# A change to a kernel

A Trainium2 kernel in raw Bass for eight cores. Each change is traced through the code before it is run; then its result is given, and at the end why.

## The inputs

From the reference program:

~~~python
kernel_name = 'mk_xattn_seq_d2_seqx_r8_3f70e7'
~~~

The reference program's inputs, by name, type and shape, before any split over the cores:

~~~text
x: float32 [32, 64, 256]
ctx_1024: float32 [32, 64, 128]
pos_1xS: int32 [1, 64]
mask_BxS_ik0: int32 [32, 64]
L0_xattn_W_mem: float32 [256, 128]
L0_xattn_W_gate: float32 [256, 512]
L0_xattn_b_gate: float32 [256]
L0_xattn_norm_w: float32 [256]
L1_xattn_ln_in_w: float32 [256]
L1_xattn_ln_post_attn_w: float32 [256]
L1_xattn_ln_post_cross_w: float32 [256]
L1_xattn_v_qkv: float32 [256, 768]
L1_xattn_l_qkv: float32 [256, 768]
L1_xattn_v_dense: float32 [256, 256]
L1_xattn_l_dense: float32 [256, 256]
L1_xattn_cq_w: float32 [256, 128]
L1_xattn_ckv_w: float32 [128, 256]
L1_xattn_cdense_w: float32 [128, 256]
L1_xattn_v_gate: float32 [256, 688]
L1_xattn_v_up: float32 [256, 688]
L1_xattn_v_down: float32 [688, 256]
L1_xattn_l_gate: float32 [256, 688]
L1_xattn_l_up: float32 [256, 688]
L1_xattn_l_down: float32 [688, 256]
~~~

## The kernel

This version passes the check below. Parts that the changes do not touch are left out, as marked.

~~~python
from contextlib import ExitStack
import concourse.bass as bass
from concourse import mybir
F32 = mybir.dt.float32
F32R = mybir.dt.float32r
I32 = mybir.dt.int32
ALU = mybir.AluOpType
ACT = mybir.ActivationFunctionType
AX_X = mybir.AxisListType.X
P = 128
B, S, D, C = 32, 64, 256, 128
CORES = 8
TOK = B * S // CORES
NT = TOK // P
KD = D // P
E = 2
HEADS = 16
HD, CHD = D // HEADS, C // HEADS
PAIRS = HEADS // 2
INNER = 688
# ... lines 21 to 26 stand in the diff
MASKED = -1e30
VB, CVB = 2 * HD + 2, 2 * CHD + 2
GU = 2 * INNER
QKV = 3 * D
STAGE = 8 * P
RING = 5
EPS_COL = D
AT_LN = P + S + 8
AT_TRIG = AT_LN + 3 * KD
# ... lines 36 to 38 left out
def build_program(nc, a, out):
    with ExitStack() as ctx:
        def sb(name, shape, dt=F32):
            return ctx.enter_context(nc.sbuf_tensor(name, shape, dt))
        def sem(name):
            return ctx.enter_context(nc.semaphore(name))
        def sems(name, n):
            return [sem(f"{name}{k}") for k in range(n)]
        qkv_hi, qkv_lo = sb("qkv_hi", [P, KD, E, QKV], F32R), sb("qkv_lo", [P, KD, E, QKV], F32R)
        gu_hi, gu_lo = sb("gu_hi", [P, KD * E * GU], F32R), sb("gu_lo", [P, KD * E * GU], F32R)
        down_hi, down_lo = sb("down_hi", [P, UNITS, E * D], F32R), sb("down_lo", [P, UNITS, E * D], F32R)
        stage = sb("stage", [P, RING, STAGE])
        w_late = sb("w_late", [P, 2 * C + KD * C + 2 * D])
        fixed = sb("fixed", [P, FIXED])
        dense_hi, dense_lo = sb("dense_hi", [P, KD, E * D], F32R), sb("dense_lo", [P, KD, E * D], F32R)
        with (nc.sbuf_tensor("xw", [P, KD * C + KD * TOK + TOK], F32) as xw,
              nc.sbuf_tensor("w_gate_x", [P, KD * D], F32) as w_gate_x,
              nc.sbuf_tensor("w_l0", [P, 2 * C + KD * D + 2 * D], F32) as w_l0,
              nc.sbuf_tensor("q0", [P, TOK], F32) as q0,
              nc.sbuf_tensor("p0", [P, 2, P], F32) as p0,
              nc.sbuf_tensor("am", [P, TOK], F32) as am,
              nc.sbuf_tensor("b_hi", [1, D], F32R) as b_hi,
              nc.sbuf_tensor("b_lo", [1, D], F32R) as b_lo,
              nc.sbuf_tensor("norm0", [P, D], F32) as norm0):
            pass
        h = sb("h", [P, NT, INNER])
        h_hi, h_lo = sb("h_hi", [P, UNITS, TOK], F32R), sb("h_lo", [P, UNITS, TOK], F32R)
        t_hi, t_lo = sb("t_hi", [P, KD, E, TOK], F32R), sb("t_lo", [P, KD, E, TOK], F32R)
        f = sb("f", [P, NT, D + 1])
        res = sb("res", [P, NT, D + 1])
        sm = sb("sm", [P, NT, 2, 512])
        v_tok = sb("v_tok", [P, NT, D])
        q_t = sb("q_t", [P, NT, 2, P])
        kblk = sb("kblk", [P, NT, 2, 2, P])
        vblk = sb("vblk", [P, NT, 2, PAIRS, VB])
        ckblk = sb("ckblk", [P, 4, TOK])
        cvblk = sb("cvblk", [P, NT, 2, PAIRS, CVB])
        ctx_n = sb("ctx_n", [P, NT, D])
        ctx_hi, ctx_lo = sb("ctx_hi", [P, NT, KD, P], F32R), sb("ctx_lo", [P, NT, KD, P], F32R)
        mi_hi, mi_lo = sb("mi_hi", [P, NT, D], F32R), sb("mi_lo", [P, NT, D], F32R)
        x2_t = sb("x2_t", [P, NT, KD, P])
        cq_t = sb("cq_t", [P, NT, P])
        cctx_n = sb("cctx_n", [P, NT, C])
        cctx_t = sb("cctx_t", [P, NT, P])
        y = sb("y", [P, NT, D])
        diag = sb("diag", [P, NT, E, P], F32R)
        ident, causal, consts = fixed[:, 0:P], fixed[:, P:P + S], fixed[:, P + S:P + S + 8]
# ... lines 86 to 88 left out
        mask_in = fixed[:, AT_MASK:AT_MASK + 2 * NT].bitcast(I32).rearrange("p (n t) -> p n t", n=2)
# ... lines 90 to 93 left out
        mask_is1, pick, pick_half = sb("mask_is1", [P, 2, NT]), sb("pick", [P, E, NT]), sb("pick_half", [P, E, NT])
        pos_f, pos_neg = sb("pos_f", [S, S]), sb("pos_neg", [S, S])
        onehot = sb("onehot", [S, 2, S])
        trig, trig_s = sb("trig", [P, 2, HD]), sb("trig_s", [P, NT, 2, HD])
        top0, sum0 = sb("top0", [P, NT]), sb("sum0", [P, 2, NT])
        top = sb("top", [P, NT, 2, 8], F32R)
        inv = sb("inv", [P, NT, PAIRS, 2])
        mean_sq, rms = sb("mean_sq", [P, 4, NT]), sb("rms", [P, 4, NT])
        both, minus_half = sb("both", [P, NT]), sb("minus_half", [P, 1])
        idle = sb("idle", [P, 2 * P], F32R)
        ps = ctx.enter_context(nc.psum_tensor("ps", [P, 8, 512], F32))
# ... lines 105 to 109 left out
        w_ctx = w_l0[:, at_ctx:]
# ... lines 111 to 113 left out
        def SC(t, c):
            return 4 * t + c
        def G(t):
            return 4 * t + 2
        def H(t):
            return 4 * t + 3
        def strip_bank(t, j):
            return (SC(t, 0), SC(t, 1), G(t), H(t))[j]
        def half_banks(t, c):
            return ps[:, strip_bank(t, 2 * c):strip_bank(t, 2 * c) + 2, 0:2 * P]
        def part_bank(t, j):
            return (SC(t, 0), SC(t, 1), G(t))[j]
        def turned_bank(t, j):
            return (H(t), SC(t, 0), SC(t, 1))[j]
        GM, TRIG, XT, Q0 = SC(0, 1), SC(0, 1), SC(1, 1), H(1)
# ... lines 129 to 136 stand in the diff
            width = 2 * PARTS[j]
            at = KD * E * 2 * WIDE * j + (k * E + e) * width
            return w[:, at:at + width]
        chunks = [(a["w_qkv"][k, e], P, QKV, qkv_hi[:, k, e], qkv_lo[:, k, e]) for k in range(KD) for e in range(E)]
        DENSE_CHUNK = len(chunks)
        chunks += [(a["w_dense"], P, KD * E * D, dense_hi[:, :, :].rearrange("p k n -> p (k n)"),
                    dense_lo[:, :, :].rearrange("p k n -> p (k n)"))]
        GU_CHUNK = len(chunks)
        for j, width in enumerate(PARTS):
          for k in range(KD):
            at = KD * E * 2 * WIDE * j + k * E * 2 * width
            cols = slice(at, at + E * 2 * width)
            chunks.append((a["w_gu"][:, cols], P, cols.stop - cols.start, gu_hi[:, cols], gu_lo[:, cols]))
        DOWN_CHUNK = len(chunks)
        dh, dl = (w[:, 0:FULL].rearrange("p n c -> p (n c)") for w in (down_hi, down_lo))
# ... lines 152 to 158 stand in the diff
            return h[:, t, j * WIDE:j * WIDE + PARTS[j]]
        def part_count(t, j):
            return t * len(PARTS) + j + 1
# ... lines 162 to 171 stand in the diff
            sem(n) for n in "xw_in fixed_in gate_m_in c_tok_in gate_x_in b_in norm_in late_in".split())
        stored = sem("stored")
        raw_in, w_hi_r, w_lo_r = (sems(n, RING) for n in "raw_in w_hi_r w_lo_r".split())
        zeroed, filled, scale_r, cq_w_r = sem("zeroed"), sem("filled"), sem("scale_r"), sem("cq_w_r")
        pos_done, trig_mm, trig_r, gm_mm, gm_r = (sem(n) for n in "pos_done trig_mm trig_r gm_mm gm_r".split())
        mask_set, is1, pick_v, picks, half_r, diag_r = (
            sem(n) for n in "mask_set is1 pick_v picks half_r diag_r".split())
        ck_mm, ck_r, cv_r = sem("ck_mm"), sem("ck_r"), sem("cv_r")
# ... lines 180 to 187 stand in the diff
        trigs_r, rope_parts, q_rope, k_rope, qt_mm, kt_mm, qt_r, kb_r = (
            sem(n) for n in "trigs_r rope_parts q_rope k_rope qt_mm kt_mm qt_r kb_r".split())
        s_mm, top_r, low_r, exp_r, pt_mm, pt_r = (sems(n, 2) for n in "s_mm top_r low_r exp_r pt_mm pt_r".split())
        pv_mm, inv_r, ctx_r = sems("pv_mm", 2), sems("inv_r", 2), sems("ctx_r", 2)
        ctxt_mm, ctx_hi_r, ctx_lo_r, dense_mm, x2_v, x2_r = (
            sem(n) for n in "ctxt_mm ctx_hi_r ctx_lo_r dense_mm x2_v x2_r".split())
        x2t_mm, x2t_r, cq_mm, cq_r = sem("x2t_mm"), sem("x2t_r"), sem("cq_mm"), sem("cq_r")
        cctxt_mm, cctxt_r, cd_mm, x3_r = sem("cctxt_mm"), sem("cctxt_r"), sem("cd_mm"), sem("x3_r")
        mi_r, mi_hi_r, mi_lo_r, mit_hi_mm, mit_lo_mm, mit_hi_r, mit_lo_r = (
            sem(n) for n in "mi_r mi_hi_r mi_lo_r mit_hi_mm mit_lo_mm mit_hi_r mit_lo_r".split())
        gu_mm, ht_mm, th_r, tg_r, h_r, h_hi_r, h_lo_r, down_mm, y_v, y_r = (
            sem(n) for n in "gu_mm ht_mm th_r tg_r h_r h_hi_r h_lo_r down_mm y_v y_r".split())
# ... lines 200 to 203 left out
        def _(sp):
            def load_chunk(n):
                src, rows, cols = chunks[n][:3]
                if n >= RING:
                    sp.wait_ge(w_lo_r[n % RING], turn(n - RING))
                sp.dma_start(stage[0:rows, n % RING, 0:cols], src).then_inc(raw_in[n % RING], 16)
# ... lines 210 to 214 left out
            sp.dma_start(b_row[:, :], a["b_gate"]).then_inc(b_in, 16)
# ... lines 216 to 221 left out
            for n in range(4, len(chunks)):
                load_chunk(n)
            for t in range(NT):
                sp.wait_ge(y_r, t + 1)
                sp.dma_start(out[t], y[:, t, :]).then_inc(stored, 16)
            sp.wait_ge(stored, 16 * NT)
        @block.scalar
        def _(act):
            def copy(out_, in_, scale=1.0):
                return act.activation(out_, in_, ACT.Copy, scale=scale)
            def split_chunk(n):
                _, rows, cols, hi, _ = chunks[n]
                act.wait_ge(raw_in[n % RING], 16 * turn(n))
                copy(hi, stage[0:rows, n % RING, 0:cols]).then_inc(w_hi_r[n % RING], 1)
# ... lines 236 to 238 left out
            def mean_square(n, t, x, width):
                act.activation(squares(n, t)[:, 0:width], x[:, t, 0:width],
                               ACT.Square, scale=float(D) ** -0.5,
                               accum_out=mean_sq[:, n, t:t + 1]).then_inc(sq_r[n], 1)
            def ck_blocks():
                act.wait_ge(ck_mm, 1)
                for m in range(4):
                    last = copy(ckblk[:, m, :], ps[:, CK, 0:TOK], consts[:, 2 + m:3 + m])
                last.then_inc(ck_r, 1)
            def q0_out(t):
                act.wait_ge(q0_mm, 1)
                copy(q0[:, tile(t)], ps[:, Q0, tile(t)], float(D) ** -0.5).then_inc(q0_r, 1)
            def bias_high():
                act.wait_ge(b_in, 16)
                copy(b_hi[:, :], b_row[:, :]).then_inc(b_hi_r, 1)
# ... lines 254 to 257 left out
            def gm_out():
                act.wait_ge(gm_mm, 1)
                copy(w_ctx[:, D:2 * D], ps[:, GM, 0:D]).then_inc(gm_r, 1)
            def p0_t_out(t):
                act.wait_ge(p0t_mm, t + 1)
                r = slice(64 * t, 64 * t + 64)
                copy(p0[r, 1, :], ps[r, SC(t, 0), 0:P]).then_inc(p0t_r, 1)
            def am_out(t):
                act.wait_ge(am_mm, t + 1)
                copy(am[:, tile(t)], ps[:, H(t), 0:P]).then_inc(am_r, 1)
            def trig_out():
                act.wait_ge(trig_mm, 1)
                copy(trig[:, :, :], ps[:, TRIG, 0:2 * HD]).then_inc(trig_r, 1)
            def mask_tables():
# ... lines 272 to 274 left out
                copy(causal_r[:, :], causal).then_inc(mask_set, 1)
            def diagonals(t):
                act.wait_ge(picks, 1)
                for e in range(E):
                    last = copy(diag[:, t, e, :], ident, pick[:, e, t:t + 1])
                last.then_inc(diag_r, 1)
            def gate(t):
                act.wait_ge(mcz_mm, t + 1)
                act.activation(f[:, t, 0:D], ps[:, G(t), D:2 * D], ACT.Tanh, scale=0.5).then_inc(tanh_r, 1)
            def squares_f(t):
                act.wait_ge(fused, t + 1)
                mean_square(0, t, f, D + 1)
            def squares_g(t):
                act.wait_ge(g_r, t + 1)
                mean_square(1, t, res, D)
            def split_ft(t):
                act.wait_ge(ft_mm, t + 1)
                act.wait_ge(scale_r, 1)
                for k in range(KD):
                    copy(t_hi[:, k, :, tile(t)], ps[:, H(t), k * E * P:(k + 1) * E * P].rearrange("p (e n) -> p e n", e=E),
                         qkv_scale[:, k:k + 1]).then_inc(ft_hi, 1)
            def trig_scale(t):
                act.wait_ge(rms_r[1], t + 1)
                if t == 0:
                    act.wait_ge(trig_r, 1)
                copy(trig_s[:, t], trig[:, :, :], rms[:, 1, t:t + 1]).then_inc(trigs_r, 1)
            def residual(t):
                act.wait_ge(rms_r[0], t + 1)
                copy(res[:, t, 0:D], res[:, t, 0:D], rms[:, 0, t:t + 1]).then_inc(x1_r, 1)
            def values_out(t):
                act.wait_ge(v_mm, t + 1)
                act.wait_ge(rms_r[1], t + 1)
                copy(v_tok[:, t, :], ps[:, H(t), 0:D], rms[:, 1, t:t + 1]).then_inc(v_r, 1)
            def fill_vblk(t):
                act.wait_ge(v_r, t + 1)
                v = v_tok[:, t, :].rearrange("p (h e c) -> p h e c", h=PAIRS, e=2)
                for b in range(2):
                    for e in range(2):
                        last = copy(vblk[64 * e:64 * e + 64, t, b, :, e * HD:(e + 1) * HD], v[64 * b:64 * b + 64, :, e, :])
                last.then_inc(vb_r, 1)
            def q_out(t):
                act.wait_ge(qt_mm, t + 1)
                copy(q_t[:, t, :, :], ps[:, G(t), 0:2 * P]).then_inc(qt_r, 1)
# ... lines 318 to 323 left out
            def probs_t_out(t, k, c):
                act.wait_ge(pt_mm[k], 2 * t + c + 1)
                copy(sm[:, t, c, :], ps[:, SC(t, c), :]).then_inc(pt_r[k], 1)
            def ctx_t_out(t):
                act.wait_ge(ctxt_mm, t + 1)
                copy(ctx_hi[:, t], ps[:, G(t), 0:D].rearrange("p (k n) -> p k n", k=KD)).then_inc(ctx_hi_r, 1)
            def squares_x2(t):
                act.wait_ge(x2_r, t + 1)
                mean_square(2, t, res, D + 1)
            def x2_t_out(t):
                act.wait_ge(x2t_mm, t + 1)
                copy(x2_t[:, t], ps[:, G(t), 0:D]).then_inc(x2t_r, 1)
            def cq_out(t):
                act.wait_ge(cq_mm, t + 1)
                copy(cq_t[:, t, :], ps[:, G(t), 2 * P:3 * P], float(CHD) ** -0.5).then_inc(cq_r, 1)
            def cctx_t_out(t):
                act.wait_ge(cctxt_mm, t + 1)
                copy(cctx_t[:, t, :], ps[:, G(t), 3 * P:4 * P]).then_inc(cctxt_r, 1)
            def squares_x3(t):
                act.wait_ge(x3_r, t + 1)
                mean_square(3, t, res, D + 1)
            def mi_high(t):
                act.wait_ge(mi_r, t + 1)
                act.wait_ge(rms_r[3], t + 1)
                copy(mi_hi[:, t, :], f[:, t, 0:D], rms[:, 3, t:t + 1]).then_inc(mi_hi_r, 1)
            def mi_high_out(t):
                act.wait_ge(mit_hi_mm, t + 1)
                copy(t_hi[:, :, :, tile(t)], ps[:, G(t), :].rearrange("p (k e n) -> p k e n", k=KD, e=E)
                     ).then_inc(mit_hi_r, 1)
            def tanh_part(t, j):
                act.wait_ge(gu_mm, part_count(t, j))
# ... lines 355 to 363 stand in the diff
            bias_high()
            exp0(0)
            exp0(1)
            diagonals(0)
            diagonals(1)
            gm_out()
            p0_t_out(0)
            p0_t_out(1)
            am_out(0)
# ... lines 373 to 452 left out
        def _(dve):
            def split_hi(n):
                _, rows, cols, hi, _ = chunks[n]
                dve.wait_ge(raw_in[n % RING], 16 * turn(n))
                dve.tensor_copy(hi, stage[0:rows, n % RING, 0:cols]).then_inc(w_hi_r[n % RING], 1)
            def split_lo(n):
                _, rows, cols, hi, lo = chunks[n]
                dve.wait_ge(w_hi_r[n % RING], turn(n))
                dve.tensor_tensor(lo, stage[0:rows, n % RING, 0:cols], f32(hi), ALU.subtract).then_inc(w_lo_r[n % RING], 1)
            def lo_part(out_, full, hi_part):
                return dve.tensor_tensor(out_, full, f32(hi_part), ALU.subtract)
            def weighted_sum(out_, in0, factor, in1):
                return dve.scalar_tensor_tensor(out=out_, in0=in0, scalar=factor, in1=in1, op0=ALU.mult, op1=ALU.add)
            def idle_zeros():
                dve.memset(f32(idle[:, :]), 0.0).then_inc(idle_set, 1)
            def fixed_columns():
                for x in (f, res):
# ... lines 470 to 477 left out
            def less_top0(t):
                src, p, highest = ps[:, SC(t, 0), 0:S], p0[:, 0, t * S:(t + 1) * S], top0[:, t:t + 1]
# ... lines 480 to 501 left out
            def picks_half():
                dve.wait_ge(picks, 1)
                dve.tensor_scalar(pick_half[:, :, :], pick[:, :, :], 0.5, None, ALU.mult).then_inc(half_r, 1)
            def bias_low():
                dve.wait_ge(b_hi_r, 1)
                lo_part(b_lo[:, :], b_row[:, :], b_hi[:, :]).then_inc(b_lo_r, 1)
# ... lines 508 to 510 left out
                dve.wait_ge(pos_done, 1)
                dve.tensor_scalar(pos_neg[:, :], pos_f[:, :], 0.0, float(S), ALU.is_lt, ALU.mult).then_inc(pos_done, 1)
                dve.wait_ge(pos_done, 2)
                dve.tensor_tensor(pos_f[:, :], pos_f[:, :], pos_neg[:, :], ALU.add).then_inc(pos_done, 1)
                dve.wait_ge(pos_done, 3)
                dve.tensor_scalar(pos_f[:, :], pos_f[:, :], 0.0, float(S - 1), ALU.max, ALU.min).then_inc(pos_done, 1)
                dve.wait_ge(pos_done, 4)
                dve.tensor_scalar(onehot[:, :, :], pos_f[:, :].unsqueeze(1).to_broadcast([S, 2, S]),
                                  consts[0:S, 7:8], None, ALU.is_equal).then_inc(pos_done, 1)
# ... lines 520 to 526 stand in the diff
                weighted_sum(x, x, 0.5, ps[:, XT, t * D:(t + 1) * D]).then_inc(fused, 1)
            def weigh(t):
                dve.wait_ge(fused, t + 1)
                dve.wait_ge(norm_in, 16)
                dve.tensor_tensor(res[:, t, 0:D], f[:, t, 0:D], norm0[:, :], ALU.mult).then_inc(g_r, 1)
            def split_ft(t):
                dve.wait_ge(ft_hi, KD * (t + 1))
                for k in range(KD):
                    dve.scalar_tensor_tensor(
                        out=t_lo[:, k, :, tile(t)], in0=ps[:, H(t), k * E * P:(k + 1) * E * P].rearrange("p (e n) -> p e n", e=E),
                        scalar=qkv_scale[:, k:k + 1], in1=f32(t_hi[:, k, :, tile(t)]), op0=ALU.mult, op1=ALU.subtract
                    ).then_inc(ft_lo, 1)
            def rotary(t, part):
                dve.wait_ge(trigs_r, t + 1)
                dve.wait_ge(qk_mm, t + 1)
                cols = slice(part * D, (part + 1) * D)
                ra, rb, qk = sm[:, t, 0, cols], ps[:, SC(t, part), 0:D], ps[:, G(t), cols]
# ... lines 544 to 553 left out
            def k_out(t):
                dve.wait_ge(kt_mm, t + 1)
                k = ps[:, H(t), D:2 * D].rearrange("p (m n) -> p m n", m=2)
# ... lines 557 to 562 left out
            def context(t, k):
                width, block_, to = ((HD, VB, ctx_n), (CHD, CVB, cctx_n))[k]
                dve.wait_ge(pv_mm[k], t + 1)
                pv = ps[:, H(t), 0:PAIRS * block_].rearrange("p (h c) -> p h c", c=block_)
                dve.reciprocal(inv[:, t, :, :], pv[:, :, 2 * width:block_]).then_inc(inv_r[k], 1)
                dve.wait_ge(inv_r[k], t + 1)
                to = to[:, t, :].rearrange("p (h e c) -> p h e c", h=PAIRS, e=2)
                for e in range(2):
                    last = dve.tensor_tensor(to[:, :, e, :], pv[:, :, e * width:(e + 1) * width],
                                             inv[:, t, :, e:e + 1].to_broadcast([P, PAIRS, width]), ALU.mult)
                last.then_inc(ctx_r[k], 1)
            def cv_blocks():
                dve.wait_ge(ck_mm, 1)
                cv = ps[:, CV, 0:TOK].rearrange("p (t h e c) -> p t h e c", t=NT, h=PAIRS, e=2)
# ... lines 577 to 581 left out
            def ctx_t_low(t):
                dve.wait_ge(ctx_hi_r, t + 1)
                lo_part(ctx_lo[:, t], ps[:, G(t), 0:D].rearrange("p (k n) -> p k n", k=KD), ctx_hi[:, t]).then_inc(ctx_lo_r, 1)
            def add_dense(t):
# ... lines 586 to 588 left out
                weighted_sum(res[:, t, 0:D], ps[:, H(t), 0:D], pick[:, 0, t:t + 1], res[:, t, 0:D]).then_inc(x2_v, 1)
                dve.wait_ge(x2_v, t + 1)
                weighted_sum(res[:, t, 0:D], ps[:, H(t), D:2 * D], pick[:, 1, t:t + 1], res[:, t, 0:D]).then_inc(x2_r, 1)
            def x3_weigh(t):
                dve.wait_ge(x3_r, t + 1)
                dve.wait_ge(late_in, 16)
                dve.tensor_tensor(f[:, t, 0:D], res[:, t, 0:D], ln_mlp, ALU.mult).then_inc(mi_r, 1)
            def add_cross(t):
                dve.wait_ge(cd_mm, t + 1)
                dve.tensor_tensor(res[:, t, 0:D], ps[:, H(t), 0:D], res[:, t, 0:D], ALU.add).then_inc(x3_r, 1)
# ... lines 599 to 602 left out
            def mi_low_out(t):
                dve.wait_ge(mit_lo_mm, t + 1)
                dve.tensor_copy(t_lo[:, :, :, tile(t)], ps[:, H(t), :].rearrange("p (k e n) -> p k e n", k=KD, e=E)
                                ).then_inc(mit_lo_r, 1)
            def mlp(t, j):
                x, width, bank = h_part(t, j), PARTS[j], ps[:, part_bank(t, j), :]
                dve.wait_ge(th_r, part_count(t, j))
                dve.scalar_tensor_tensor(out=x, in0=x, scalar=1.0, in1=bank[:, 0:width],
                                         op0=ALU.add, op1=ALU.mult).then_inc(tg_r, 1)
                dve.wait_ge(tg_r, part_count(t, j))
# ... lines 613 to 630 stand in the diff
            ones_in_blocks()
            less_top0(0)
            mask_bits()
            pick_first()
            less_top0(1)
            shares0(0)
            pick_second()
            shares0(1)
# ... lines 639 to 697 left out
        def _(pool):
            def split_lo(n):
                _, rows, cols, hi, lo = chunks[n]
                pool.wait_ge(w_hi_r[n % RING], turn(n))
                pool.tensor_tensor(lo, stage[0:rows, n % RING, 0:cols], f32(hi), ALU.subtract).then_inc(w_lo_r[n % RING], 1)
# ... lines 703 to 752 left out
        def _(pe):
            def mm(o, lhs, rhs, start=True, stop=True):
                return pe.matmul(o, lhs, rhs, start=start, stop=stop, skip_group_check=True)
            def product(o, lh, ll, rh, rl, start=False, stop=False):
                mm(o, lh, rh, start, False)
                mm(o, lh, rl, False, False)
                return mm(o, ll, rh, False, stop)
            def keep_warm(n, bank):
                for _ in range(n):
                    mm(ps[:, bank, 0:2 * P], idle[:, 0:P], idle[:, :])
            def idle_product(bank):
                mm(ps[:, bank, 0:2 * P], idle[:, 0:P], idle[:, :])
            def warm_start():
                idle_product(H(0))
            def warm_gate():
                pe.wait_ge(p0t_r, 1)
                idle_product(SC(0, 0))
            def warm_keys(t):
                pe.wait_ge(v_r, t + 1)
                idle_product(H(t))
            def warm_half(t, k):
                pe.wait_ge(exp_r[k], 2 * t + 1)
                idle_product(SC(t, 1))
            def warm_probs(t, k):
                pe.wait_ge(exp_r[k], 2 * t + 2)
                idle_product(G(t))
            def warm_dense(t):
                pe.wait_ge(ctx_lo_r, t + 1)
                idle_product(G(t))
            def warm_cross(t):
                pe.wait_ge(x2_r, t + 1)
                idle_product(H(t))
            def warm_norm():
                pe.wait_ge(pt_r[1], 1)
                idle_product(SC(0, 0))
            def gate_bias(t):
                pe.wait_ge(zeroed, 2)
                pe.wait_ge(b_lo_r, 1)
                for part in (b_hi, b_lo):
                    mm(ps[:, G(t), D:2 * D], ones_row[:, :], part[:, :], False, False)
            def q0_product():
                pe.wait_ge(xw_in, 16)
                for k in range(KD):
                    last = mm(ps[:, Q0, 0:TOK], w_mem[:, k * C:(k + 1) * C], x_t[:, k, :], k == 0, k == KD - 1)
                last.then_inc(q0_mm, 1)
            def gm_product():
                pe.wait_ge(gate_m_in, 16)
                for k in range(KD):
                    last = mm(ps[:, GM, 0:D], w_mem[:, k * C:(k + 1) * C], w_gate_m[:, k * D:(k + 1) * D], k == 0, k == KD - 1)
                last.then_inc(gm_mm, 1)
            def trig_product():
                pe.wait_ge(pos_done, 5)
                pe.wait_ge(gm_r, 1)
                mm(ps[:, TRIG, 0:2 * HD], onehot[:, :, :], trig_tab).then_inc(trig_mm, 1)
            def gate_x(t, k):
                pe.wait_ge(gate_x_in, 16)
                z = ps[:, G(t), D:2 * D]
                mm(z, x_t[:, k, tile(t)], w_gate_x[:, k * D:(k + 1) * D], k == 0, False)
            def x_tokens():
                pe.wait_ge(xw_in, 16)
                pe.wait_ge(fixed_in, 16)
                for t in range(NT):
                    for k in range(KD):
                        at = (t * KD + k) * P
                        last = pe.transpose(ps[:, XT, at:at + P], x_t[:, k, tile(t)], ident)
                last.then_inc(xt_mm, 1)
            def scores0(t):
                pe.wait_ge(q0_r, t + 1)
                for b in range(2):
                    c = slice(t * P + b * S, t * P + (b + 1) * S)
                    last = mm(ps[64 * b:64 * b + 64, SC(t, 0), 0:S], q0[:, c], c_t[:, c])
                last.then_inc(sc0_mm, 1)
            def probs0_t(t):
                pe.wait_ge(p0_r, t + 1)
                pe.wait_ge(fixed_in, 16)
                r = slice(64 * t, 64 * t + 64)
                p = p0[:, 0, t * S:(t + 1) * S]
                if t == 0:
                    last = pe.transpose(ps[r, SC(t, 0), 0:P], p, ident)
                else:
                    last = mm(ps[r, SC(t, 0), 0:P], p, ident)
                last.then_inc(p0t_mm, 1)
            def attend0(t):
                pe.wait_ge(p0t_r, t + 1)
                pe.wait_ge(c_tok_in, 16)
                if t == NT - 1:
                    pe.wait_ge(q0_r, NT)
                r = slice(64 * t, 64 * t + 64)
                for b in range(2):
                    last = mm(ps[:, H(t), b * S:(b + 1) * S], c_tok[r, b, :], p0[r, 1, b * S:(b + 1) * S])
                last.then_inc(am_mm, 1)
            def context_gate(t):
# ... lines 845 to 851 stand in the diff
                mm(ps[:, CK, 0:TOK], w_ckv[:, 0:C], c_t)
                for t in range(NT):
                    last = mm(ps[:, CV, t * P:(t + 1) * P], c_t[:, tile(t)], w_ckv[:, C:2 * C])
                last.then_inc(ck_mm, 1)
            def fused_t(t):
                pe.wait_ge(fused, t + 1)
                pe.wait_ge(diag_r, t + 1)
                for k in range(KD):
                    last = mm(ps[:, H(t), k * E * P:(k + 1) * E * P], f[:, t, k * P:(k + 1) * P], f32(diag[:, t]))
                last.then_inc(ft_mm, 1)
            def qkv_high(t, k):
                pe.wait_ge(ft_hi, KD * t + k + 1)
                for e in range(E):
                    pe.wait_ge(w_lo_r[(k * E + e) % RING], turn(k * E + e))
                    mm(ps[:, G(t), :], t_hi[:, k, e, tile(t)], qkv_hi[:, k, e, 0:2 * D], k + e == 0, False)
                    mm(ps[:, G(t), :], t_hi[:, k, e, tile(t)], qkv_lo[:, k, e, 0:2 * D], False, False)
            def qkv_low(t):
                for k in range(KD):
                    pe.wait_ge(ft_lo, KD * t + k + 1)
                    for e in range(E):
                        last = mm(ps[:, G(t), :], t_lo[:, k, e, tile(t)], qkv_hi[:, k, e, 0:2 * D], False, k + e == KD + E - 2)
                last.then_inc(qk_mm, 1)
            def qkv_values(t):
                pe.wait_ge(ft_lo, KD * (t + 1))
                w = slice(2 * D, 3 * D)
                for k in range(KD):
                    for e in range(E):
                        pe.wait_ge(w_lo_r[(k * E + e) % RING], turn(k * E + e))
                        last = product(ps[:, H(t), 0:D], t_hi[:, k, e, tile(t)], t_lo[:, k, e, tile(t)], qkv_hi[:, k, e, w],
                                       qkv_lo[:, k, e, w], k + e == 0, k + e == KD + E - 2)
                last.then_inc(v_mm, 1)
            def mask(t, idle_products=0):
                if t == 0:
                    pe.wait_ge(mask_set, 1)
                    pe.wait_ge(am_r, 1)
                keep_warm(idle_products, SC(t, 0))
# ... lines 888 to 890 left out
            def causal_rows(t, c):
                for j in range(2 * c, 2 * c + 2):
                    mm(ps[:, strip_bank(t, j), 0:2 * P], ident_r[:, :],
                       causal_r[:, :].unsqueeze(1).to_broadcast([P, 4, S]), True, False)
            def keys_t(t, idle_products=0):
                pe.wait_ge(v_r, t + 1)
                keep_warm(idle_products, H(t))
                pe.wait_ge(k_rope, t + 1)
                for i in range(2, 4):
                    last = pe.transpose(ps[:, H(t), i * P:(i + 1) * P], sm[:, t, 0, i * P:(i + 1) * P], ident)
                last.then_inc(kt_mm, 1)
            def queries_t(t):
                pe.wait_ge(q_rope, t + 1)
                for i in range(2):
                    last = pe.transpose(ps[:, G(t), i * P:(i + 1) * P], sm[:, t, 0, i * P:(i + 1) * P], ident)
                last.then_inc(qt_mm, 1)
            def scores(t):
# ... lines 908 to 910 left out
                for m in range(2):
                    for j in range(4):
                        for b in range(2):
                            r, s = slice(32 * j, 32 * j + 32), slice(b * S, (b + 1) * S)
                            last = mm(ps[64 * b:64 * b + 64, strip_bank(t, j), m * P:(m + 1) * P], q_t[r, t, m, s],
# ... lines 916 to 918 left out
            def cross_scores(t):
# ... lines 920 to 922 left out
                for j in range(4):
                    for b in range(2):
                        r, s = slice(32 * j, 32 * j + 32), slice(b * S, (b + 1) * S)
                        last = mm(ps[64 * b:64 * b + 64, strip_bank(t, j), 0:2 * P], cq_t[r, t, s],
# ... lines 927 to 935 left out
            def probs_t(t, k, c):
                pe.wait_ge(exp_r[k], 2 * t + c + 1)
                for i in range(4):
                    last = pe.transpose(ps[:, SC(t, c), i * P:(i + 1) * P], sm[:, t, c, i * P:(i + 1) * P], ident)
                last.then_inc(pt_mm[k], 1)
            def values(t, k, c):
# ... lines 942 to 947 left out
                blocks, width = ((vblk, VB), (cvblk, CVB))[k]
                for h in range(PAIRS):
                    j, m = (h % 4, h // 4) if k == 0 else (h // 2, h % 2)
                    if j // 2 != c:
                        continue
                    at = j % 2 * 2 * P + m * P
                    for b in range(2):
                        last = mm(ps[64 * b:64 * b + 64, H(t), h * width:(h + 1) * width],
                                  sm[:, t, c, at + b * S:at + (b + 1) * S], blocks[:, t, b, h, :])
                if c == 1:
                    last.then_inc(pv_mm[k], 1)
            def context_t(t):
                pe.wait_ge(ctx_r[0], t + 1)
                for k in range(KD):
                    last = pe.transpose(ps[:, G(t), k * P:(k + 1) * P], ctx_n[:, t, k * P:(k + 1) * P], ident)
                last.then_inc(ctxt_mm, 1)
            def dense(t):
                pe.wait_ge(w_lo_r[DENSE_CHUNK % RING], turn(DENSE_CHUNK))
                pe.wait_ge(ctx_hi_r, t + 1)
                for k in range(KD):
                    mm(ps[:, H(t), :], ctx_hi[:, t, k, :], dense_hi[:, k, :], k == 0, False)
                    mm(ps[:, H(t), :], ctx_hi[:, t, k, :], dense_lo[:, k, :], False, False)
                pe.wait_ge(ctx_lo_r, t + 1)
                for k in range(KD):
                    last = mm(ps[:, H(t), :], ctx_lo[:, t, k, :], dense_hi[:, k, :], False, k == KD - 1)
                last.then_inc(dense_mm, 1)
            def cross_input_t(t):
                pe.wait_ge(x2_r, t + 1)
                for k in range(KD):
                    last = pe.transpose(ps[:, G(t), k * P:(k + 1) * P], res[:, t, k * P:(k + 1) * P], ident)
                last.then_inc(x2t_mm, 1)
            def cross_q(t):
                pe.wait_ge(x2t_r, t + 1)
                pe.wait_ge(cq_w_r, 1)
                for k in range(KD):
                    last = mm(ps[:, G(t), 2 * P:3 * P], w_cq[:, k * C:(k + 1) * C], x2_t[:, t, k, :], k == 0, k == KD - 1)
                last.then_inc(cq_mm, 1)
            def cross_context_t(t):
                pe.wait_ge(ctx_r[1], t + 1)
                pe.transpose(ps[:, G(t), 3 * P:4 * P], cctx_n[:, t, :], ident).then_inc(cctxt_mm, 1)
            def cross_dense(t):
                pe.wait_ge(cctxt_r, t + 1)
                mm(ps[:, H(t), 0:D], cctx_t[:, t, :], w_cdense).then_inc(cd_mm, 1)
            def mlp_input_t(t):
                pe.wait_ge(mi_hi_r, t + 1)
                for k in range(KD):
                    last = mm(ps[:, G(t), k * E * P:(k + 1) * E * P], mi_hi[:, t, k * P:(k + 1) * P], diag[:, t])
# ... lines 995 to 997 left out
                for k in range(KD):
                    last = mm(ps[:, H(t), k * E * P:(k + 1) * E * P], mi_lo[:, t, k * P:(k + 1) * P], diag[:, t])
                last.then_inc(mit_lo_mm, 1)
            def gate_up(t, j):
                pe.wait_ge(mit_hi_r, t + 1)
                o = ps[:, part_bank(t, j), 0:2 * PARTS[j]]
                for k in range(KD):
                    n = GU_CHUNK + KD * j + k
                    pe.wait_ge(w_lo_r[n % RING], turn(n))
                    for e in range(E):
                        mm(o, t_hi[:, k, e, tile(t)], gu_part(gu_hi, j, k, e), k + e == 0, False)
                        mm(o, t_hi[:, k, e, tile(t)], gu_part(gu_lo, j, k, e), False, False)
                pe.wait_ge(mit_lo_r, t + 1)
                for k in range(KD):
                    for e in range(E):
                        last = mm(o, t_lo[:, k, e, tile(t)], gu_part(gu_hi, j, k, e), False, k + e == KD + E - 2)
                last.then_inc(gu_mm, 1)
# ... lines 1015 to 1036 stand in the diff
            x_tokens()
            warm_start()
            warm_start()
            warm_start()
            warm_start()
            warm_start()
            warm_start()
            warm_start()
            warm_start()
# ... lines 1046 to 1053 left out
            gate_x(0, 1)
            gm_product()
            probs0_t(0)
            probs0_t(1)
            gate_bias(0)
            attend0(0)
            attend0(1)
            gate_x(1, 0)
            context_gate(0)
# ... lines 1063 to 1068 stand in the diff
            warm_gate()
            warm_gate()
            warm_gate()
            warm_gate()
            warm_gate()
            warm_gate()
            fused_t(0)
            fused_t(1)
            qkv_high(0, 0)
# ... lines 1078 to 1234 left out
def kernel(**inputs):
    import numpy as np
    import concourse.bacc as bacc
    from concourse.bass_utils import run_bass_kernel_spmd as run
    v = {n: np.ascontiguousarray(x) for n, x in inputs.items()}
    def by_k(w):
        return w.reshape(-1, P, w.shape[1]).transpose(1, 0, 2).reshape(P, -1)
    x, cx = v["x"].reshape(CORES, TOK, D), v["ctx_1024"].reshape(CORES, TOK, C)
    x_t = x.transpose(0, 2, 1).reshape(CORES, KD, P, TOK).transpose(0, 2, 1, 3).reshape(CORES, P, KD * TOK)
    w_mem = np.broadcast_to(by_k(v["L0_xattn_W_mem"]), (CORES, P, KD * C))
    ctx_tok = cx.reshape(CORES, NT, 2, S, C).transpose(0, 1, 3, 2, 4).reshape(CORES, P, 2 * C)
    types = v["mask_BxS_ik0"].reshape(-1)
    split = {
        "xw": np.concatenate([w_mem, x_t, cx.transpose(0, 2, 1)], axis=2),
# ... lines 1249 to 1252 left out
    w_gate_m = np.concatenate([by_k(wg[D:]), v["L0_xattn_W_mem"].T], axis=1)
    w_qkv = np.concatenate([v[f"L1_xattn_{e}_qkv"] for e in experts], axis=1).reshape(KD, P, E, QKV).transpose(0, 2, 1, 3)
    w_dense = by_k(np.concatenate([v[f"L1_xattn_{e}_dense"] for e in experts], axis=1))
    w_late = np.concatenate([v["L1_xattn_ckv_w"], by_k(v["L1_xattn_cq_w"]), v["L1_xattn_cdense_w"],
                             np.broadcast_to(v["L1_xattn_ln_post_attn_w"], (P, D))], axis=1)
    w_gu = np.zeros((P, KD * E * GU), np.float32)
    for e, name in enumerate(experts):
        for u, kind in enumerate(("gate", "up")):
            w = v[f"L1_xattn_{name}_{kind}"].reshape(KD, P, INNER)
            for k in range(KD):
                for j, width in enumerate(PARTS):
                    at = KD * E * 2 * WIDE * j + ((k * E + e) * 2 + u) * width
                    w_gu[:, at:at + width] = w[k, :, j * WIDE:j * WIDE + width]
    downs = np.concatenate([v[f"L1_xattn_{e}_down"] for e in experts], axis=1)
    ln = np.stack([v[n].reshape(KD, P).T for n in ("L1_xattn_ln_in_w", "L1_xattn_ln_post_cross_w",
                                                   "L0_xattn_norm_w")], axis=1)
    p = np.arange(P)
    fixed = np.zeros((P, FIXED), np.float32)
    fixed[:, 0:P] = np.eye(P)
    fixed[:, P:P + S] = np.where(np.arange(S)[None, :] <= (p % S)[:, None], 0.0, MASKED)
# ... lines 1273 to 1276 left out
    fixed[:, P + S + 6] = p % S != S - 1
    fixed[:, P + S + 7] = p
    inv_freq = (1.0 / np.float32(10000.0) ** (np.arange(0, HD, 2, dtype=np.float32) / np.float32(HD))).astype(np.float32)
    angle = np.outer(np.arange(S, dtype=np.float32), inv_freq).astype(np.float32)
    cos, sin = np.cos(angle), np.sin(angle)
    fixed[:, AT_LN:AT_LN + 3 * KD] = ln.reshape(P, 3 * KD)
    fixed[0:S, AT_TRIG:AT_TRIG + 2 * HD] = np.concatenate([cos, cos, -sin, sin], axis=1)
    fixed[:, AT_POS:AT_POS + S] = v["pos_1xS"].reshape(1, S).astype(np.int32).view(np.float32)
    mask = np.stack([types, np.roll(types, -1)]).reshape(2, CORES, NT, P).transpose(1, 3, 0, 2)
# ... lines 1286 to 1294 stand in the diff
    nc = bacc.Bacc("TRN2", target_bir_lowering=False, num_devices=1)
    a = {n: nc.dram_tensor(f"in_{n}", x.shape, mybir.dt.from_np(x.dtype), kind="ExternalInput").ap()
         for n, x in {**shared, **per_core[0]}.items()}
    out = nc.dram_tensor("out_y", (NT, P, D), F32, kind="ExternalOutput").ap()
    build_program(nc, a, out)
    r = run(nc, [{f"in_{n}": x for n, x in {**shared, **mine}.items()} for mine in per_core],
            core_ids=list(range(CORES)))
    return np.concatenate([r.results[c]["out_y"] for c in range(CORES)], axis=0).reshape(B, S, D)
~~~

## The check

Each version is built for the chip and then run in the instruction-level simulator with its race detector on. The run must end, and the outputs must be finite and agree with the reference within bounds. A version can fail by a data race, a semaphore race, a deadlock, NaN or inf, wrong values, a read of memory that it has not written, or a refusal by the build. The simulator fills memory that was never written with NaN and refuses most reads of bytes that still belong to an earlier tile.

## Change 1, to the kernel above

~~~diff
--- before.py
+++ after.py
@@ -21,6 +21,7 @@
 FULL = INNER // P
 LEFT = INNER - FULL * P
 UNITS = FULL + 1
+HALF = P // 2
 WIDE = 2 * P
 PARTS = tuple(min(WIDE, INNER - at) for at in range(0, INNER, WIDE))
 EPS = 1e-6
@@ -129,8 +130,6 @@
         CK, CV = SC(0, 0), SC(0, 1)
         def tile(t):
             return slice(t * P, (t + 1) * P)
-        def inner(n):
-            return slice(0, P if n < FULL else LEFT)
         def blocks_of(j):
             return range(2 * j, 2 * j + (2 if j < len(PARTS) - 1 else UNITS - 2 * j))
         def gu_part(w, j, k, e):
@@ -152,7 +151,7 @@
         for n in range(0, FULL, 2):
             cols = slice(n * E * D, min(n + 2, FULL) * E * D)
             chunks.append((a["w_down"][:, cols], P, cols.stop - cols.start, dh[:, cols], dl[:, cols]))
-        chunks.append((a["w_down_left"], LEFT, E * D, down_hi[0:LEFT, FULL], down_lo[0:LEFT, FULL]))
+        chunks.append((a["w_down_left"], P, E * D, down_hi[:, FULL], down_lo[:, FULL]))
         def turn(n):
             return n // RING + 1
         def h_part(t, j):
@@ -162,10 +161,7 @@
         def turned_parts(t, j):
             bank = ps[:, turned_bank(t, j), 0:2 * P].rearrange("p (n c) -> p n c", c=P)
             n = 2 * j
-            if j < len(PARTS) - 1:
-                return [(h_hi[:, n:n + 2, tile(t)], h_lo[:, n:n + 2, tile(t)], bank)]
-            return [(h_hi[:, n, tile(t)], h_lo[:, n, tile(t)], bank[:, 0]),
-                    (h_hi[0:LEFT, n + 1, tile(t)], h_lo[0:LEFT, n + 1, tile(t)], bank[0:LEFT, 1])]
+            return h_hi[:, n:n + 2, tile(t)], h_lo[:, n:n + 2, tile(t)], bank
         def down_chunk(n):
             return DOWN_CHUNK + (n // 2 if n < FULL else (FULL + 1) // 2)
         xw_in, fixed_in, gate_m_in, c_tok_in, gate_x_in, b_in, norm_in, late_in = (
@@ -180,8 +176,8 @@
         idle_set, b_hi_r, b_lo_r = sem("idle_set"), sem("b_hi_r"), sem("b_lo_r")
         q0_mm, q0_r, sc0_mm, top0_r, low0_r, exp0_r, sum0_r, inv0_r, p0_r = (
             sem(n) for n in "q0_mm q0_r sc0_mm top0_r low0_r exp0_r sum0_r inv0_r p0_r".split())
-        p0t_mm, p0t_r, am_mm, am_r, mcz_mm, tanh_r, gated, fused, g_r, xt_mm = (
-            sem(n) for n in "p0t_mm p0t_r am_mm am_r mcz_mm tanh_r gated fused g_r xt_mm".split())
+        p0t_mm, p0t_r, am_mm, am_r, mcz_mm, mem_mm, tanh_r, gated, fused, g_r, xt_mm = (
+            sem(n) for n in "p0t_mm p0t_r am_mm am_r mcz_mm mem_mm tanh_r gated fused g_r xt_mm".split())
         sq_r, vsum_r, rms_r, x1_r = sems("sq_r", 4), sem("vsum_r"), sems("rms_r", 4), sem("x1_r")
         ft_mm, ft_hi, ft_lo, qk_mm, v_mm, v_r, vb_r = (
             sem(n) for n in "ft_mm ft_hi ft_lo qk_mm v_mm v_r vb_r".split())
@@ -355,9 +351,8 @@
                 act.activation(h_part(t, j), ps[:, part_bank(t, j), 0:PARTS[j]], ACT.Tanh, scale=0.5).then_inc(th_r, 1)
             def split_h(t, j):
                 act.wait_ge(ht_mm, part_count(t, j))
-                for hi, _, turned in turned_parts(t, j):
-                    last = copy(hi, turned)
-                last.then_inc(h_hi_r, 1)
+                hi, _, turned = turned_parts(t, j)
+                copy(hi, turned).then_inc(h_hi_r, 1)
             act.preload_act_table(ACT.Exp)
             q0_out(0)
             q0_out(1)
@@ -520,7 +515,8 @@
             def fuse(t):
                 x = f[:, t, 0:D]
                 dve.wait_ge(tanh_r, t + 1)
-                dve.scalar_tensor_tensor(out=x, in0=x, scalar=1.0, in1=ps[:, G(t), 0:D],
+                dve.wait_ge(mem_mm, t + 1)
+                dve.scalar_tensor_tensor(out=x, in0=x, scalar=1.0, in1=ps[:, SC(t, 0), 0:D],
                                          op0=ALU.add, op1=ALU.mult).then_inc(gated, 1)
                 dve.wait_ge(gated, t + 1)
                 dve.wait_ge(xt_mm, 1)
@@ -613,18 +609,19 @@
                 dve.tensor_tensor(x, x, bank[:, width:2 * width], ALU.mult).then_inc(h_r, 1)
             def h_low(t, j):
                 dve.wait_ge(h_hi_r, part_count(t, j))
-                for hi, lo, turned in turned_parts(t, j):
-                    last = lo_part(lo, turned, hi)
-                last.then_inc(h_lo_r, 1)
+                hi, lo, turned = turned_parts(t, j)
+                lo_part(lo, turned, hi).then_inc(h_lo_r, 1)
             def result(t):
+                first, second = ps[:, H(t), 0:D], ps[:, G(t), 0:D]
                 dve.wait_ge(half_r, 1)
                 dve.wait_ge(down_mm, t + 1)
-                weighted_sum(res[:, t, 0:D], ps[:, H(t), 0:D], pick_half[:, 0, t:t + 1], res[:, t, 0:D]).then_inc(y_v, 1)
-                dve.wait_ge(y_v, t + 1)
-                second = ps[:, H(t), D:2 * D]
-                if t == NT - 1:
-                    second = ps[:, G(t), 0:D]
+                weighted_sum(res[:, t, 0:D], first, pick_half[:, 0, t:t + 1], res[:, t, 0:D]).then_inc(y_v, 1)
+                if t == 0:
+                    dve.wait_ge(y_v, 1)
+                    weighted_sum(res[:, t, 0:D], ps[:, H(t), D:2 * D], pick_half[:, 1, t:t + 1], res[:, t, 0:D]).then_inc(y_v, 1)
+                else:
                     dve.wait_ge(down_mm, t + 2)
+                dve.wait_ge(y_v, t + 2)
                 weighted_sum(y[:, t, :], second, pick_half[:, 1, t:t + 1], res[:, t, 0:D]).then_inc(y_r, 1)
             idle_zeros()
             fixed_columns()
@@ -845,7 +842,11 @@
                 pe.wait_ge(gm_r, 1)
                 pe.wait_ge(am_r, t + 1)
                 pe.wait_ge(gate_m_in, 16)
-                mm(ps[:, G(t), :], am[:, tile(t)], w_ctx, False, True).then_inc(mcz_mm, 1)
+                mm(ps[:, G(t), D:2 * D], am[:, tile(t)], w_ctx[:, D:2 * D], False, True).then_inc(mcz_mm, 1)
+            def context_memory(t):
+                pe.wait_ge(gm_r, 1)
+                pe.wait_ge(am_r, t + 1)
+                mm(ps[:, SC(t, 0), 0:D], am[:, tile(t)], w_ctx[:, 0:D]).then_inc(mem_mm, 1)
             def ctx_kv():
                 pe.wait_ge(late_in, 16)
                 pe.wait_ge(pv_mm[0], 1)
@@ -1015,22 +1016,43 @@
             def turn_h(t, j):
                 pe.wait_ge(h_r, part_count(t, j))
                 for n in blocks_of(j):
-                    r = inner(n)
-                    width, at = r.stop, (n - 2 * j) * P
-                    last = pe.transpose(ps[0:width, turned_bank(t, j), at:at + P], h[:, t, n * P:n * P + width], ident)
+                    at = (n - 2 * j) * P
+                    if n < FULL:
+                        last = pe.transpose(ps[:, turned_bank(t, j), at:at + P], h[:, t, n * P:n * P + P], ident)
+                        continue
+                    for r in (slice(0, HALF), slice(HALF, P)):
+                        last = mm(ps[r, turned_bank(t, j), at:at + P], h[:, t, INNER - HALF:INNER], ident)
                 last.then_inc(ht_mm, 1)
             def down(t):
-                parts = [(H(t), slice(0, E * D))] if t < NT - 1 else [(H(t), slice(0, D)), (G(t), slice(D, E * D))]
-                for bank, cols in parts:
-                    for n in range(UNITS):
+                def units(bank, cols, which, first, last_unit):
+                    for n in which:
                         if t == 0:
                             pe.wait_ge(w_lo_r[down_chunk(n) % RING], turn(down_chunk(n)))
                         if bank == H(t) and n % 2 == 0:
                             pe.wait_ge(h_lo_r, part_count(t, n // 2))
-                        r = inner(n)
-                        last = product(ps[:, bank, 0:cols.stop - cols.start], h_hi[r, n, tile(t)], h_lo[r, n, tile(t)],
-                                       down_hi[r, n, cols], down_lo[r, n, cols], n == 0, n == UNITS - 1)
-                    last.then_inc(down_mm, 1)
+                        last = product(ps[:, bank, 0:cols.stop - cols.start], h_hi[:, n, tile(t)], h_lo[:, n, tile(t)],
+                                       down_hi[:, n, cols], down_lo[:, n, cols], n == first, n == last_unit)
+                    return last
+                def left_units():
+                    if t == 0:
+                        pe.wait_ge(w_lo_r[down_chunk(FULL) % RING], turn(down_chunk(FULL)))
+                        pe.wait_ge(h_lo_r, part_count(t, FULL // 2))
+                    terms = [(h_hi, down_hi), (h_hi, down_lo), (h_lo, down_hi)]
+                    ends = []
+                    for i, (lhs, rhs) in enumerate(terms):
+                        for e, bank in enumerate((H(t), G(t))):
+                            r = slice(HALF * e, HALF * e + HALF)
+                            ends.append(mm(ps[:, bank, 0:D], lhs[r, FULL, tile(t)], rhs[r, FULL, e * D:(e + 1) * D],
+                                           e == 1 and i == 0, t == 1 - e and i == len(terms) - 1))
+                    return ends[-2]
+                if t == 0:
+                    units(H(t), slice(0, E * D), range(FULL - 1), 0, None)
+                    left_units()
+                    units(H(t), slice(0, E * D), range(FULL - 1, FULL), 0, FULL - 1).then_inc(down_mm, 1)
+                else:
+                    units(H(t), slice(0, D), range(FULL), 0, None)
+                    left_units().then_inc(down_mm, 1)
+                    units(G(t), slice(D, E * D), range(FULL), None, FULL - 1).then_inc(down_mm, 1)
             pe.wait_ge(idle_set, 1)
             keep_warm(12, H(0))
             q0_product()
@@ -1063,6 +1085,8 @@
             gate_x(1, 1)
             gate_bias(1)
             context_gate(1)
+            context_memory(0)
+            context_memory(1)
             trig_product()
             warm_gate()
             warm_gate()
@@ -1286,9 +1310,12 @@
     tables = np.broadcast_to(fixed, (CORES, P, FIXED)).copy()
     tables[:, :, AT_MASK:AT_MASK + 2 * NT] = np.ascontiguousarray(mask.astype(np.int32)).view(np.float32).reshape(CORES, P, 2 * NT)
     split["fixed"] = tables
+    w_left = np.zeros((P, E * D), np.float32)
+    for at in (HALF - LEFT, P - LEFT):
+        w_left[at:at + LEFT] = downs[FULL * P:]
     shared = {
         "w_gate_x": by_k(wg[:D]), "w_gate_m": w_gate_m, "norm": np.broadcast_to(v["L0_xattn_norm_w"], (P, D)), "w_late": w_late, "w_dense": w_dense, "w_qkv": w_qkv, "w_gu": w_gu, "w_down": by_k(downs[:FULL * P]),
-        "w_down_left": downs[FULL * P:], "b_gate": v["L0_xattn_b_gate"].reshape(1, D),
+        "w_down_left": w_left, "b_gate": v["L0_xattn_b_gate"].reshape(1, D),
     }
     shared = {n: np.ascontiguousarray(x) for n, x in shared.items()}
     per_core = [{n: np.ascontiguousarray(x[c]) for n, x in split.items()} for c in range(CORES)]
~~~

### Trace

**Step 1. The diff in order.**
- `HALF = 64` is added. With INNER = 688: FULL = 5, LEFT = 48, UNITS = 6, PARTS = (256, 256, 176).
- `inner` is removed. The last weight chunk and `turned_parts` now use 128 partitions; `split_h` and `h_low` issue one instruction each.
- Semaphore `mem_mm` is added. `fuse` waits on it and reads `ps[:, SC(t, 0), 0:D]` instead of `ps[:, G(t), 0:D]`.
- `result`: tile 0 has three weighted sums over H and G, with new `y_v` counts.
- `context_gate` writes only G(t) columns 256:512. `context_memory` writes SC(t, 0) columns 0:256.
- `turn_h` writes the last 64 columns of `h` to partitions 0:64 and 64:128. `down` gains `left_units` on H and G.
- Both `context_memory` calls are placed before `trig_product()`.
- On the host, `w_left` is [128, 512], with rows 16:64 and 80:128 filled.

**Step 2. Chunk shapes.** The last chunk is `a["w_down_left"]`, 128 x 512, going to `down_hi[:, FULL]`, which is [128, 512]. The staging slot has 1024 columns. There are 4 QKV chunks, 1 dense, 6 gate/up (5..10), 3 down (11..13) and the left chunk 14. `down_chunk(5)` = 11 + 3 = 14, so the index matches.

**Step 3. Does the duplicated remainder hold the right numbers?** `h[:, t, 624:688]` gives rows 0:16 = columns 624..639, already counted in unit 4, and rows 16:64 = columns 640..687. `w_left` has zeros in rows 0:16 and 64:80 and `downs[640:]` at 16:64 and 80:128. The duplicates meet zero weights. Each `mm` has a [128, 64] stationary operand, a [128, 128] moving operand and a [64, 128] output, in separate quadrants of SC(t, 1). A start flag clears bits, not the data of unit 4 in columns 0:128. All 128 partitions are therefore written before `split_h` reads `[P, 2, P]`, and the reading side waits on `ht_mm`.

**Step 4. `down(0)`.** Units 0..3 go to H(0) = bank 3, all 512 columns, with start at unit 0 only. `left_units` waits for chunk 14 and for `h_lo_r` at `part_count(0, 2)` = 3. It adds expert 0 from rows 0:64 into H(0) 0:256 and starts expert 1 from rows 64:128 in G(0) = bank 2. The start is at e = 1, i = 0 and the stop at e = 1, i = 2. Unit 4 then finishes H(0) and raises `down_mm` to 1. Could G(0) still have a reader from `mlp(0, 2)`? The chain `h_r` -> `ht_mm` -> `h_hi_r` -> `h_lo_r` >= 3 closes that. The two row tiles write different banks, as the Trainium skill's PSUM page requires of row tiles that may overlap.

**Step 5. `down(1)`.** Units 0..4 go to H(1) = 7, with `h_lo_r` waits of 4, 5 and 6. The remainder adds to H(1) and starts G(1) = 6. `ends[-2]` is the i = 2, e = 0 product, the last write to H(1), and it raises `down_mm` to 2. Units 0..4 of expert 1 then add to G(1) with no second start, and unit 4 raises it to 3. `result(1)` reads H after 2 and G after 3.

**Step 6. `y_v`.** Tile 0 increments to 1, waits 1, increments to 2, waits `t + 2` = 2 and then reads `res`. Tile 1 increments to 3 and waits 3. The sums are H(0) left half, H(0) right half and G(0), each with the proper expert weight. The counts agree, taking `result(0)` before `result(1)`; those calls are left out.

**Step 7. Earlier contents of SC(t, 0) at `context_memory`.** The bank held gate scores, then `probs0_t` output read by `p0_t_out`. `attend0(t)` waits `p0t_r` >= t + 1 and `am_r` follows it, so `pe.wait_ge(am_r, t + 1)` orders the new write behind the ScalarE read. The `w_ctx[:, 0:D]` bytes arrive under `gate_m_in`, which TensorE has already waited for. Operand shapes [128, 128] and [128, 256] are legal. GM and TRIG are SC(0, 1), bank 1, so they do not overlap SC(0, 0).

**Step 8. Do the new bytes survive until `fuse`?** The printed TensorE order is `context_gate(1)`, `context_memory(0)`, `context_memory(1)`, `trig_product()`, six `warm_gate()`, `fused_t(0)`. The unchanged helper is:
`pe.wait_ge(p0t_r, 1)` then `idle_product(SC(0, 0))`,
and `idle_product` is `mm(ps[:, bank, 0:2 * P], idle[:, 0:P], idle[:, :])`, with start and stop defaulting to True. The region is bank 0, columns 0:256, all 128 partitions: exactly the bytes of `context_memory(0)`. `idle` is zero by `dve.memset(f32(idle[:, :]), 0.0)`.

**Step 9. Is anything between them?** `p0t_r` >= 1 was met before `attend0(0)`, so it holds nothing. `trig_product` waits `pos_done` >= 5 and `gm_r` >= 1. `gm_r` is long met, and `pos_done` counts position-table steps, none of which depends on `fuse(0)` by any printed line. The reader is `fuse(0)`, which waits `tanh_r` >= 1 and `mem_mm` >= 1, then takes `in1=ps[:, SC(t, 0), 0:D]`. It increments `gated`, later `fused`. TensorE first waits on `fused` in `fused_t(0)`, after all six idle products. The VectorE read and six TensorE writes to one bank and the same bytes are thus unordered.

**Step 10. Did the old placement have this hazard?** The memory product was in G(0) columns 0:256, and `warm_gate` touched bank 0, which had no pending reader once `p0t_r` reached 1. Moving the product into bank 0 made the filler harmful. By the PSUM page of the Trainium skill, TensorE write against VectorE read in one bank and quadrant is a collision. If the idle products land first, `fuse(0)` multiplies by zero and tile 0 is wrong. Tile 1 uses bank 4, which `warm_gate` does not touch.

**Step 11. Weighing.** The down-projection rework closes in all traced places. The missing order between `warm_gate` and `fuse(0)` is present on every schedule, because no semaphore links them. Wrong values would be its consequence, and the race detector is expected to report the unordered access to bank 0 first. The forecast is a data race on `ps` bank SC(0, 0).

Verdict before the run: it fails with a data race (chance of passing: 3 in 100).

### Result

The version failed with a data race.

~~~text
PsumBankConflict: PSUM bank conflict (core 0): DVE READ(ps) and the earlier PE WRITE(ps) both use PSUM bank 0, partitions 0-31, and nothing orders them: the earlier instruction is PE instruction #64 and engine DVE is only synchronized with PE instructions through #54.
Prior Instruction I-705 :  PE Matmult wait:S[p0t_r]>=1 out=[dt.float32@ps_set:[[4096, 128], [1, 256]]] in=[dt.float32r@idle_set:[[256, 128], [1, 256]], dt.float32r@idle_set:[[256, 128], [1, 128]]] start_tensor_calc=True stop_tensor_calc=True tile_size=(128, 128) tile_position=(0, 0) 
Current Instruction I-358 : DVE TensorScalarPtr wait:S[mem_mm]>=1 out=[dt.float32@f_set:[[514, 128], [1, 256]]] in=[dt.float32@f_set:[[514, 128], [1, 256]], 1, dt.float32@ps_set:[[4096, 128], [1, 256]]] op0=AluOpType.add reverse0=False op1=AluOpType.mult reverse1=False apply_transpose=False is_tensor_scalar_addr=False is_scalar_tensor_tensor=True is_tensor_tensor_scan=False negate_second_output=False  update:S[gated]++1
~~~

## Trying a fix

Steps 8 and 9 found this: I-705 is an idle product of `warm_gate` in bank 0, I-358 the read in `fuse(0)`; PE #64 lies past #54. The filler needs a bank without pending readers: H(0), once `am_r` shows `am_out(0)` done.

~~~diff
--- before.py
+++ after.py
@@ -763,6 +763,6 @@
                 idle_product(H(0))
             def warm_gate():
-                pe.wait_ge(p0t_r, 1)
-                idle_product(SC(0, 0))
+                pe.wait_ge(am_r, 1)
+                idle_product(H(0))
             def warm_keys(t):
                 pe.wait_ge(v_r, t + 1)
~~~

The fillers leave bank 0 alone until `fuse(0)` has read it. In H(0) the last printed reader is `am_out(0)`, covered by `am_r`, and `fused_t(0)` later starts that bank afresh on the same queue. `am_r` is already met by `context_gate(1)`, so no wait cycle arises. The remaining risk is a left-out reader of H(0) or a fault in the new down projection, such as its row tiles, hidden until now. Chance of passing: 86 in 100.

The patched version passed the check.

The pass confirms that H(0) is free for the filler and that the reworked down projection and `y_v` counts hold in the simulator; the patched version was not run on a chip. The patch cures the fault and gives up nothing of the change. The wait `pe.wait_ge(am_r, 1)` adds no order, since `context_gate(1)` has already waited for 2. By the printed lines, placing both `context_memory` calls after the eight `warm_gate()` calls would mend it too; that was not run.

## Why change 1 failed

The rule is in the message and on the Trainium skill's PSUM page: two engines on one bank and quadrant need an order between them. Before the change, `fuse` read `G(t)`, and the `p0t_r` wait put the filler behind the ScalarE read of bank 0 in `p0_t_out(0)`. By that page a chip would be harmed wherever the read and a write overlap in time, through a collision error and wrong reads.

The trace in hindsight. Steps 8 and 9 decided it, and their argument holds: the filler covers exactly the bytes of `context_memory(0)`, and `mem_mm` gives no order for later TensorE writes. Their count of six idle products is false: two `warm_gate()` calls stand in the diff's context and six more in the printed lines after it, so there are eight. The cause does not turn on the count.

Step 6 took the order of the `result` calls from left-out lines and said so. Step 7 placed `w_ctx[:, 0:D]` under `gate_m_in` although the definition of `at_ctx` and that load are not printed. The patched version's pass settles in the simulator the doubts about the duplicated remainder, the split `down` and the `y_v` counts. The overwrite by zeros in step 10 was not observed: the run reports the missing order, not values.

To carry over. When a product moves to another PSUM bank, list every access to that bank that can come before its reader is done, warm-up matmuls included, and see how each is ordered against the product and the reader. A wait on the product's own semaphore orders the reader after it, but not before later writes.
